# A change to a kernel

A Trainium2 kernel in Tile for eight cores. Each change is traced through the code before it is run; then its result is given, and at the end why.

## The inputs

From the reference program:

~~~python
kernel_name = 'mk_seq_postln_d1_jaxref_r8_ff2d49'
_drawn_inputs = setup_float32
def setup_float32(seed: int=0):
    np.random.seed(seed)
    _w = jnp.asarray
    def _L0_attn_setup():
        import jax, jax.numpy as jnp
        import numpy as np
        B, S, D = (2, 256, 256)
        H, G = (16, 4)
        HD = D // H
        KV = HD * G
        key = jax.random.key(0)
        ks = jax.random.split(key, 5)
        scale = 1.0 / np.sqrt(D)
        return {'x': jax.random.normal(ks[0], (B, S, D), dtype=jnp.float32), 'Wqkv': jax.random.normal(ks[1], (D, D + 2 * KV), dtype=jnp.float32) * scale, 'bqkv': jax.random.normal(ks[2], (D + 2 * KV,), dtype=jnp.float32) * 0.01, 'Wout': jax.random.normal(ks[3], (D, D), dtype=jnp.float32) * scale, 'bout': jax.random.normal(ks[4], (D,), dtype=jnp.float32) * 0.01}
    _L0_attn_in = _L0_attn_setup()
    def _L0_ffn_setup():
        import jax, jax.numpy as jnp
        import numpy as np
        GROUP_SIZE = 64
        def ternary_quant(w_fp32, g=GROUP_SIZE):
            w = w_fp32.astype(jnp.bfloat16)
            w_g = w.reshape(-1, g)
            scale = jnp.clip(jnp.mean(jnp.abs(w_g), axis=-1, keepdims=True), 1e-08, None)
            q = jnp.clip(jnp.round(w_g / scale), -1, 1)
            w_hat = (q * scale).reshape(w.shape)
            return w + jax.lax.stop_gradient(w_hat - w)
        def rms_norm(x):
            eps = jnp.finfo(x.dtype).eps.astype(jnp.float32)
            xf = x.astype(jnp.float32)
            inv = jax.lax.rsqrt(jnp.mean(xf * xf, axis=-1, keepdims=True) + eps)
            return (xf * inv).astype(x.dtype)
        key = jax.random.key(0)
        k1, k2, k3 = jax.random.split(key, 3)
        B, S, D = (2, 256, 256)
        H = 4 * D
        x = jax.random.normal(k1, (B, S, D), dtype=jnp.float32).astype(jnp.bfloat16)
        w_gate_up = jax.random.normal(k2, (2 * H, D), dtype=jnp.float32) * 0.02
        w_proj = jax.random.normal(k3, (D, H), dtype=jnp.float32) * 0.02
        return {'x': x, 'w_gate_up': w_gate_up, 'w_proj': w_proj}
    _L0_ffn_in = _L0_ffn_setup()
    _d = {'L0_attn_x': _L0_attn_in['x'], 'L0_attn_Wqkv': _L0_attn_in['Wqkv'], 'L0_attn_bqkv': _L0_attn_in['bqkv'], 'L0_attn_Wout': _L0_attn_in['Wout'], 'L0_attn_bout': _L0_attn_in['bout'], 'L0_ffn_w_gate_up': _L0_ffn_in['w_gate_up'], 'L0_ffn_w_proj': _L0_ffn_in['w_proj']}
    _x0 = _d['L0_attn_x']
    _d['L0_attn_x'] = jax.random.normal(jax.random.fold_in(jax.random.key(0), 1), (16, 256, 256), dtype=_x0.dtype)
    del _x0
    return _d
def setup_float32(seed=0):
    import zlib
    import numpy as np
    out = dict(_drawn_inputs(seed))
    spreads = {}
    factors = {'L0_attn_bqkv': 5.485, 'L0_attn_bout': 5.462}
    for name, (base, spread) in spreads.items():
        noise = np.random.default_rng([zlib.crc32(name.encode()), seed]).standard_normal(out[name].shape)
        drawn = base * np.exp(spread * noise) if base else spread * noise
        out[name] = jnp.asarray(drawn.astype(out[name].dtype))
    for name, factor in factors.items():
        out[name] = (out[name] * factor).astype(out[name].dtype)
    return out
def setup_inputs():
    return {k: jnp.asarray(v).astype(jnp.bfloat16) for k, v in setup_float32(0).items()}
~~~

## The kernel

This version passes the check below.

~~~python
from contextlib import ExitStack
from concourse import mybir, bass
from concourse.libnrt import ArmIdentity
from concourse.kernels.custom_comms.operand import get_peer_info
ALL = ("core_a", "core_b", "hbm")
BF = mybir.dt.bfloat16
F32 = mybir.dt.float32
ACT = mybir.ActivationFunctionType
ALU = mybir.AluOpType
AX = mybir.AxisListType
ET = mybir.EngineType
MAGIC = 12582912.0
ORDER = """
ident mset D D D D D D trx0 trx1 xe0 D wkp D xe1 wqp1 D bq K0 K1 qsA wqp0 V0 bps D bcol D qsB Ke0 trx3 qmA D
Ke1 Q0 xe3 Ve0 Q3 Qe00 Qe01 qmB K3 qrA V3 Qe31 S0 Ke3 S1 qrB E0 Q1 Qe30 qzB Ve3 V1 qzA trx2 E1 S2 Qe11 wTB
Qe10 D D E2 D Ve1 S3 xe2 wTA weB Q2 wsB E3 weA V2 S4 wsA Qe20 K2 PV00 Qe21 Ve2 E4 Ke2 S5 PV01 E5 S6 N0 D D D D
E6 D A0 S7 Ae0 PV10 E7 B0 S8 L0 D E8 PV11 S9 Lp0 N1 D E9 D S10 D A1 D D Ln0 Ae1 D PV20 E10 B1 C0 S11 L1 S12
E11 Ce0 G01 Lp1 E12 G00 Ln1 PV21 a01 C1 S13 a00 N2 S14 Ce1 D E13 m01 D G03 m00 A2 G02 a03 q01 E14 S15 m03 PV30
q00 D a02 D q03 G10 E15 m02 Ae2 D PV31 q02 v10 B2 a10 N3 G11 L2 A3 Lp2 Y0 Ae3 m10 a11 q10 Ln2 R0 m11 B3 i0 C2
q11 Y1 L3 ip0 Ce2 z0 Lp3 G20 R1 Ln3 a20 G22 v20 i1 zp0 C3 D a22 G21 Ce3 ip1 o0 m22 G30 m20 a21 z1 v21 G23 sd0
a30 q22 G31 q20 m21 a23 m30 G32 zp1 q21 m23 a31 G33 q30 o1 q23 Y2 v31 a33 sd1 m31 a32 m33 R2 m32 q31 q33 Y3
q32 i2 ip2 z2 R3 i3 ip3 zp2 z3 o2 sd2 zp3 o3 sd3
""".split()
ENG = dict(
Ae0="DVE", Ae1="DVE", Ae2="ACT", Ae3="ACT", Ce0="DVE", Ce1="ACT", Ce2="DVE", Ce3="DVE", Ke0="ACT", Ke1="DVE",
Ke2="DVE", Ke3="DVE", Ln0="ACT", Ln1="DVE", Ln2="ACT", Ln3="DVE", Qe00="DVE", Qe01="ACT", Qe10="DVE",
Qe11="DVE", Qe20="DVE", Qe21="DVE", Qe30="DVE", Qe31="ACT", Ve0="DVE", Ve1="DVE", Ve2="ACT", Ve3="DVE",
bcol="ACT", bq="ACT", m10="DVE", m20="Pool", m21="DVE", m31="Pool", o0="ACT", o1="ACT", o2="DVE", o3="DVE",
q00="DVE", q01="Pool", q02="Pool", q03="DVE", q10="Pool", q11="ACT", q20="DVE", q21="ACT", q22="ACT",
q23="DVE", q30="DVE", q31="ACT", q32="ACT", q33="DVE", qmA="Pool", qmB="Pool", qzA="DVE", qzB="Pool",
wkp="Pool", wqp0="ACT", wqp1="Pool", xe0="ACT", xe1="ACT", xe2="DVE", xe3="DVE")
CFG = dict(
mode0='t', nq0=4, late0=0, mode1='s', nq1=2, late1=1, mode2='s', nq2=4, late2=0, mode3='s', nq3=4, late3=0,
ev01=1, ev00=1, ev02=1, ev21=1, ev31=1, ev10=1, ev13=1, ev20=1, ev12=1)
def input_shard_spec():
    return {
        "L0_attn_x": (ALL, None, None),
        "L0_ffn_w_gate_up": (ALL, None),
        "L0_ffn_w_proj": (None, ALL),
    }
def kernel(tc, ins, outs):
    nc = tc.nc
    out = outs[0]
    x, wqkv, bqkv = ins["L0_attn_x"], ins["L0_attn_Wqkv"], ins["L0_attn_bqkv"]
    wout, bout = ins["L0_attn_Wout"], ins["L0_attn_bout"]
    wgu, wpj = ins["L0_ffn_w_gate_up"], ins["L0_ffn_w_proj"]
    phys = {ArmIdentity(k, n=128).logical: k for k in range(128)}
    p0 = ArmIdentity(phys[0], n=128).pa
    sum_incs = sum(get_peer_info(ArmIdentity(phys[r], n=128).pa, p0).peer_dma_mask.bit_count() for r in range(1, 8))
    with ExitStack() as es:
        cp = es.enter_context(tc.sbuf_pool(name="const", bufs=1))
        wk = es.enter_context(tc.sbuf_pool(name="work", bufs=2))
        ptp = es.enter_context(tc.sbuf_pool(name="pt", bufs=8))
        psc = es.enter_context(tc.psum_pool(name="psc", bufs=2))
        psb = es.enter_context(tc.psum_pool(name="psb", bufs=4))
        def T(shape, dt, name):
            return cp.tile(shape, dt, name=name)
        xs = T([128, 4, 256], BF, "xs")
        wq_raw = T([128, 2, 384], BF, "wq_raw")
        wl = T([128, 768], BF, "wl")
        brow = T([1, 384], BF, "brow")
        borow = T([1, 256], BF, "borow")
        wo = T([128, 2, 256], BF, "wo")
        ident = T([128, 128], BF, "ident")
        dz = T([128, 384], BF, "dz")
        wqp = T([128, 2, 16, 32], BF, "wqp")
        wkp = T([128, 2, 4, 32], BF, "wkp")
        ones_row = T([1, 128], BF, "ones_row")
        ones_col = T([128, 1], BF, "ones_col")
        mhalf = T([128, 1], F32, "mhalf")
        bqrow = T([1, 16, 32], BF, "bqrow")
        bkrow = T([1, 4, 32], BF, "bkrow")
        v1 = T([128, 4, 4, 17], BF, "v1")
        warm = T([128, 1], F32, "warm")
        bcol = T([128, 8], F32, "bcol")
        xT = T([128, 4, 2, 128], BF, "xT")
        kT = T([128, 4, 128], BF, "kT")
        qT = T([128, 4, 4, 128], BF, "qT")
        wall = T([128, 8, 768], BF, "wall")
        recv = T([128, 8, 4, 256], BF, "recv")
        wsend = T([128, 768], BF, "wsend")
        wabs = T([128, 12], F32, "wabs")
        wsc = T([128, 12], BF, "wsc")
        wrc = T([128, 12], F32, "wrc")
        wrt = T([128, 12, 64], BF, "wrt")
        wqz = T([128, 12, 64], BF, "wqz")
        cc = es.enter_context(tc.collective(replica_groups=[list(range(8))], shared_outs=[wall[:], recv[:]], sems=6))
        es.enter_context(tc.manual_schedule(engines={ET.PE, ET.Activation, ET.DVE, ET.Pool, ET.SP}))
        V = {"DVE": nc.vector, "Pool": nc.gpsimd}
        def copy(eng, out, in_):
            if eng == "ACT":
                nc.scalar.activation(out=out, in_=in_, func=ACT.Copy)
            else:
                V[eng].tensor_copy(out=out, in_=in_)
        flat3 = lambda t: t.rearrange("p a b -> p (a b)")
        xr = x[:, :, :].rearrange("b (j p) d -> p (b j) d", p=128)
        nc.sync.dma_start(out=xs[:, 0:2, :], in_=xr[:, 0:2, :])
        nc.scalar.dma_start(out=wq_raw[:], in_=wqkv[:, :].rearrange("(k p) n -> p k n", p=128))
        nc.sync.dma_start(out=brow[:], in_=bqkv[:].rearrange("(o n) -> o n", o=1))
        nc.sync.dma_start(out=wl[:, 0:512].rearrange("p (a d) -> p a d", a=2),
                          in_=wgu[:, :].rearrange("(a p) d -> p a d", p=128))
        nc.sync.dma_start(out=wl[:, 512:768].rearrange("p (a d) -> p a d", a=2),
                          in_=wpj[:, :].rearrange("(a p) d -> p a d", p=128))
        nc.sync.dma_start(out=xs[:, 2:4, :], in_=xr[:, 2:4, :])
        nc.sync.dma_start(out=wo[:], in_=wout[:, :].rearrange("(k p) n -> p k n", p=128))
        nc.sync.dma_start(out=borow[:], in_=bout[:].rearrange("(o n) -> o n", o=1))
        slots = {}
        def bank(name, shape, dt=F32):
            if name not in slots:
                slots[name] = psb.tile(shape, dt, name=name, tag="b")
            return slots[name]
        def pair(name):
            if name not in slots:
                slots[name] = psc.tile([128, 2, 512], F32, name=name, tag="sc")
            return slots[name]
        tasks = {}
        def task(name, fn, alloc=None):
            tasks[name] = (fn, alloc)
        def layer(name, alloc=None):
            def deco(fn):
                task(name, fn, alloc)
                return fn
            return deco
        @layer("ident")
        def _():
            nc.gpsimd.memset(ident[:], 1.0)
            nc.gpsimd.affine_select(out=ident[:], in_=ident[:], compare_op=ALU.is_equal, fill=0.0,
                                    base=0, pattern=[[-1, 128]], channel_multiplier=1)
        @layer("mset")
        def _():
            nc.vector.memset(warm[:], 0.0)
            nc.vector.memset(dz[:], 1.0)
            nc.vector.memset(bqrow[:], 0.0)
            nc.vector.memset(bkrow[:], 0.0)
            nc.vector.memset(bkrow[:, :, 16:17], 1.0)
            nc.vector.memset(ones_row[:], 1.0)
            nc.vector.memset(wqp[:, :, :, 16:32], 0.0)
            nc.vector.memset(wkp[:, :, :, 16:32], 0.0)
            nc.vector.memset(v1[:, :, :, 16:17], 1.0)
            nc.vector.memset(ones_col[:], 1.0)
            nc.vector.memset(mhalf[:], -0.5)
            nc.scalar.activation(out=warm[:], in_=warm[:], func=ACT.Exp)
        task("wkp", lambda e: copy(e, wkp[:, :, :, 0:16],
                                   wq_raw[:, :, 256:320].rearrange("p k (g d) -> p k g d", d=16)))
        for k in range(2):
            task(f"wqp{k}", lambda e, k=k: copy(e, wqp[:, k, :, 0:16],
                                                wq_raw[:, k, 0:256].rearrange("p (h d) -> p h d", d=16)))
        @layer("bq")
        def _(e):
            copy(e, bqrow[:, :, 0:16], brow[:, 0:256].rearrange("p (h d) -> p h d", d=16))
            copy(e, bkrow[:, :, 0:16], brow[:, 256:320].rearrange("p (h d) -> p h d", d=16))
        @layer("bps", lambda: bank("bps", [128, 512]))
        def _():
            bps = bank("bps", [128, 512])
            for c in range(4):
                nc.tensor.matmul(bps[:, c:c + 1], lhsT=flat3(bqrow[:, 4 * c:4 * c + 4, :]), rhs=ones_row[:, 0:1],
                                 start=True, stop=True)
            nc.tensor.matmul(bps[:, 4:5], lhsT=flat3(bkrow[:]), rhs=ones_row[:, 0:1], start=True, stop=True)
        task("bcol", lambda e: copy(e, bcol[:, 0:5], slots["bps"][:, 0:5]))
        def projections(u):
            tpn, kpn, qpn, vpn = f"tp{u}", f"kp{u}", f"qp{u}", f"vp{u}"
            @layer(f"trx{u}", lambda: bank(tpn, [128, 2, 128], BF))
            def _():
                tp = bank(tpn, [128, 2, 128], BF)
                for kc in range(2):
                    nc.tensor.transpose(tp[:, kc, :], xs[:, u, kc * 128:(kc + 1) * 128], ident[:])
            task(f"xe{u}", lambda e: copy(e, xT[:, u], slots[tpn][:]))
            @layer(f"K{u}", lambda: bank(kpn, [128, 512]))
            def _():
                kp = bank(kpn, [128, 512])
                for kc in range(2):
                    nc.tensor.matmul(kp[:, 0:128], lhsT=flat3(wkp[:, kc]), rhs=xT[:, u, kc, :],
                                     start=(kc == 0), stop=(kc == 1))
            @layer(f"Ke{u}")
            def _(e):
                if e == "ACT":
                    nc.scalar.activation(out=kT[:, u], in_=slots[kpn][:, 0:128], func=ACT.Identity, bias=bcol[:, 4:5])
                else:
                    nc.vector.tensor_scalar(out=kT[:, u], in0=slots[kpn][:, 0:128], scalar1=bcol[:, 4:5],
                                            scalar2=None, op0=ALU.add)
            @layer(f"Q{u}", lambda: bank(qpn, [128, 512]))
            def _():
                qp = bank(qpn, [128, 512])
                for c in range(4):
                    for kc in range(2):
                        nc.tensor.matmul(qp[:, c * 128:(c + 1) * 128], lhsT=flat3(wqp[:, kc, 4 * c:4 * c + 4, :]),
                                         rhs=xT[:, u, kc, :], start=(kc == 0), stop=(kc == 1))
            def q_evac(e, h):
                qp = slots[qpn]
                if e == "ACT":
                    for c in (2 * h, 2 * h + 1):
                        nc.scalar.activation(out=qT[:, u, c, :], in_=qp[:, c * 128:(c + 1) * 128], func=ACT.Identity,
                                             bias=bcol[:, c:c + 1])
                else:
                    nc.vector.tensor_tensor(
                        out=qT[:, u, 2 * h:2 * h + 2, :],
                        in0=qp[:, h * 256:(h + 1) * 256].rearrange("p (c t) -> p c t", c=2),
                        in1=bcol[:, 2 * h:2 * h + 2].unsqueeze(2).to_broadcast([128, 2, 128]), op=ALU.add)
            task(f"Qe{u}0", lambda e: q_evac(e, 0))
            task(f"Qe{u}1", lambda e: q_evac(e, 1))
            @layer(f"V{u}", lambda: bank(vpn, [128, 512]))
            def _():
                vp = bank(vpn, [128, 512])
                nc.tensor.matmul(vp[:, 0:64], lhsT=ones_row[:], rhs=brow[:, 320:384], start=True, stop=False)
                for kc in range(2):
                    nc.tensor.matmul(vp[:, 0:64], lhsT=xT[:, u, kc, :], rhs=wq_raw[:, kc, 320:384],
                                     start=False, stop=(kc == 1))
            task(f"Ve{u}", lambda e: copy(e, v1[:, u, :, 0:16], slots[vpn][:, 0:64].rearrange("p (g d) -> p g d", d=16)))
        def quant(h, g0, g1):
            n = g1 - g0
            G = slice(g0, g1)
            raw = wl[:].rearrange("p (g e) -> p g e", e=64)[:, G]
            bc = lambda t: t[:, G].unsqueeze(2).to_broadcast([128, n, 64])
            wtn = "wT" + h
            @layer("qs" + h)
            def _():
                nc.vector.tensor_reduce(out=wabs[:, G], in_=raw, axis=AX.X, op=ALU.add, apply_absolute_value=True)
                nc.vector.tensor_scalar(out=wsc[:, G], in0=wabs[:, G], scalar1=1.0 / 64, scalar2=1e-8,
                                        op0=ALU.mult, op1=ALU.max)
                nc.vector.reciprocal(out=wrc[:, G], in_=wsc[:, G])
            task("qm" + h, lambda e: V[e].tensor_tensor(out=wrt[:, G], in0=raw, in1=bc(wrc), op=ALU.mult))
            @layer("qr" + h)
            def _():
                nc.vector.tensor_scalar(out=wrt[:, G], in0=wrt[:, G], scalar1=MAGIC, scalar2=MAGIC,
                                        op0=ALU.add, op1=ALU.subtract)
                nc.vector.tensor_scalar(out=wrt[:, G], in0=wrt[:, G], scalar1=1.0, scalar2=-1.0,
                                        op0=ALU.min, op1=ALU.max)
            task("qz" + h, lambda e: V[e].tensor_tensor(out=wqz[:, G], in0=wrt[:, G], in1=bc(wsc), op=ALU.mult))
            @layer("wT" + h, lambda: bank(wtn, [128, n * 64], BF))
            def _():
                wt = bank(wtn, [128, n * 64], BF)
                wqf = wqz[:].rearrange("p g e -> p (g e)")
                for a in range(2):
                    if h == "A":
                        for kc in range(2):
                            nc.tensor.transpose(wt[:, kc * 256 + a * 128: kc * 256 + a * 128 + 128],
                                                wqf[:, a * 256 + kc * 128: a * 256 + kc * 128 + 128], ident[:])
                    else:
                        nc.tensor.transpose(wt[:, a * 128:(a + 1) * 128], wqf[:, 512 + a * 128: 640 + a * 128], ident[:])
            task("we" + h, lambda: nc.vector.tensor_copy(out=wsend[:, g0 * 64:g1 * 64], in_=slots[wtn][:]))
            @layer("ws" + h)
            def _():
                sem = cc.sems[0 if h == "A" else 5]
                dst, src = wall[:, :, g0 * 64:g1 * 64], wsend[:, g0 * 64:g1 * 64]
                inc = cc.remote_dma_broadcast_einops(dst, src, remote_sem=sem, repeat="R p f -> S p R f")
                cc.wait_inc(sem, inc, acquire=[dst])
        pts = {}
        def attention(i):
            u, gp, kb = i // 4, (i // 2) % 2, i % 2
            b = u // 2
            scn = f"sc{i}"
            @layer(f"S{i}", lambda: pair(scn))
            def _():
                sc = pair(scn)
                for k in range(2):
                    r = slice(32 * (2 * gp + k), 32 * (2 * gp + k) + 32)
                    nc.tensor.matmul(sc[:, k, :], lhsT=kT[r, 2 * b + kb, :], rhs=flat3(qT[r, u]), start=True, stop=True)
            @layer(f"E{i}")
            def _():
                pts[i] = ptp.tile([128, 2, 4, 128], BF, name="pt", tag="pt")
                nc.scalar.activation(out=pts[i][:].rearrange("p i c t -> p (i c t)"), in_=flat3(slots[scn][:]),
                                     func=ACT.Exp, scale=1.0 / 16)
            if kb == 1:
                pvn = f"pv{u}"
                @layer(f"PV{u}{gp}", (lambda: bank(pvn, [128, 16, 17])) if gp == 0 else None)
                def _():
                    pv = bank(pvn, [128, 16, 17])
                    for k in range(2):
                        for c in range(4):
                            for kk in range(2):
                                nc.tensor.matmul(pv[:, 4 * c + 2 * gp + k, :], lhsT=pts[4 * u + 2 * gp + kk][:, k, c, :],
                                                 rhs=v1[:, 2 * b + kk, 2 * gp + k, :], start=(kk == 0), stop=(kk == 1))
        def rsqrt_in(src, mul, eps, tag):
            r = wk.tile([128, 1], F32, name=tag, tag=tag)
            nc.vector.tensor_scalar(out=r[:], in0=src, scalar1=mul, scalar2=eps, op0=ALU.mult, op1=ALU.add)
            return r
        def pow_half(r):
            nc.gpsimd.tensor_tensor(out=r[:], in0=r[:], in1=mhalf[:], op=ALU.pow)
        def ln_stats(src, tag):
            st = wk.tile([128, 6], F32, name="st" + tag, tag="st" + tag)
            nc.vector.bn_stats(out=st[:], in_=src)
            mv = wk.tile([128, 2], F32, name="mv" + tag, tag="mv" + tag)
            nc.vector.bn_aggr(out=mv[:], in_=st[:])
            return mv, rsqrt_in(mv[:, 1:2], 1.0, 1e-5, "r" + tag)
        def ln_apply(e, dst, src, mv, r, tag):
            if e == "ACT":
                nmr = wk.tile([128, 1], F32, name="n" + tag, tag="n" + tag)
                nc.vector.tensor_scalar(out=nmr[:], in0=mv[:, 0:1], scalar1=r[:], scalar2=-1.0, op0=ALU.mult, op1=ALU.mult)
                nc.scalar.activation(out=dst, in_=src, func=ACT.Identity, scale=r[:], bias=nmr[:])
            else:
                nc.vector.tensor_scalar(out=dst, in0=src, scalar1=mv[:, 0:1], scalar2=r[:],
                                        op0=ALU.subtract, op1=ALU.mult)
        def post(u):
            otn, yn, xtn, y2n = f"ot{u}", f"y{u}", f"xt{u}", f"y2{u}"
            st = {}
            x1 = T([128, 256], BF, f"x1_{u}")
            x1T = T([128, 2, 128], BF, f"x1T_{u}")
            @layer(f"N{u}")
            def _():
                pv = slots[f"pv{u}"]
                rs = wk.tile([128, 16, 1], F32, name="rs", tag="rs")
                nc.vector.reciprocal(out=rs[:], in_=pv[:, :, 16:17])
                st["on"] = wk.tile([128, 16, 16], BF, name="on", tag="on")
                nc.vector.tensor_tensor(out=st["on"][:], in0=pv[:, :, 0:16], in1=rs[:].to_broadcast([128, 16, 16]),
                                        op=ALU.mult)
            @layer(f"A{u}", lambda: bank(otn, [128, 2, 128], BF))
            def _():
                ot = bank(otn, [128, 2, 128], BF)
                onf = st["on"][:].rearrange("p h d -> p (h d)")
                for k in range(2):
                    nc.tensor.transpose(ot[:, k, :], onf[:, k * 128:(k + 1) * 128], ident[:])
            @layer(f"Ae{u}")
            def _(e):
                st["oT"] = wk.tile([128, 2, 128], BF, name="oT", tag="oT")
                copy(e, st["oT"][:], slots[otn][:])
            @layer(f"B{u}", lambda: bank(yn, [128, 512]))
            def _():
                y = bank(yn, [128, 512])[:, 0:256]
                nc.tensor.matmul(y, lhsT=ident[:], rhs=xs[:, u, :], start=True, stop=False)
                nc.tensor.matmul(y, lhsT=ones_row[:], rhs=borow[:], start=False, stop=False)
                for k in range(2):
                    nc.tensor.matmul(y, lhsT=st["oT"][:, k, :], rhs=wo[:, k, :], start=False, stop=(k == 1))
            @layer(f"L{u}")
            def _():
                st["a"] = ln_stats(slots[yn][:, 0:256], "a")
            task(f"Lp{u}", lambda: pow_half(st["a"][1]))
            task(f"Ln{u}", lambda e: ln_apply(e, x1[:], slots[yn][:, 0:256], *st["a"], "a"))
            @layer(f"C{u}", lambda: bank(xtn, [128, 2, 128], BF))
            def _():
                xt = bank(xtn, [128, 2, 128], BF)
                for k in range(2):
                    nc.tensor.transpose(xt[:, k, :], x1[:, k * 128:(k + 1) * 128], ident[:])
            task(f"Ce{u}", lambda e: copy(e, x1T[:], slots[xtn][:]))
            mode, nq, late = CFG[f"mode{u}"], CFG[f"nq{u}"], CFG[f"late{u}"]
            w = 1024 // nq
            hT = T([128, 8, 128], BF, f"hT{u}")
            hs = T([128, 8, 128], BF, f"hs{u}")
            def ffn(h):
                gun = f"gu{u}{h}"
                hh = flat3(hT[:, h * 8 // nq:(h + 1) * 8 // nq, :])
                hq = flat3(hs[:, h * 8 // nq:(h + 1) * 8 // nq, :])
                p = {}
                def alloc():
                    if late:
                        t = pair(gun)
                        return t[:, 0, 0:w], t[:, 1, 0:w]
                    if nq == 2:
                        return bank(gun, [128, 512])[:], bank(gun + "u", [128, 512])[:]
                    t = bank(gun, [128, 512])
                    return t[:, 0:w], t[:, w:2 * w]
                @layer(f"G{u}{h}", lambda: (pair(gun) if late else bank(gun, [128, 512])))
                def _():
                    p["gu"] = alloc()
                    for dst, base in zip(p["gu"], (0, 4)):
                        for i in range(8 // nq):
                            c = h * 8 // nq + i
                            for k in range(2):
                                o = k * 256 + (c % 2) * 128
                                nc.tensor.matmul(dst[:, i * 128:(i + 1) * 128], lhsT=wall[:, base + c // 2, o:o + 128],
                                                 rhs=x1T[:, k, :], start=(k == 0), stop=(k == 1))
                @layer(f"a{u}{h}")
                def _():
                    if mode == "t":
                        p["s"] = wk.tile([128, 512], F32, name="th", tag="th")[:, 0:w]
                        nc.scalar.activation(out=p["s"], in_=p["gu"][0], func=ACT.Tanh, scale=0.5)
                    else:
                        p["s"] = wk.tile([128, 512], BF, name="sg", tag="sg")[:, 0:w]
                        nc.scalar.activation(out=p["s"], in_=p["gu"][0], func=ACT.Silu)
                @layer(f"v{u}{h}")
                def _():
                    p["v"] = wk.tile([128, 512], BF, name="uv", tag="uv")[:, 0:w]
                    nc.scalar.activation(out=p["v"], in_=p["gu"][1], func=ACT.Copy)
                @layer(f"m{u}{h}")
                def _(e="DVE"):
                    if mode == "t":
                        nc.vector.scalar_tensor_tensor(out=p["s"], in0=p["s"], scalar=1.0, in1=p["gu"][0],
                                                       op0=ALU.add, op1=ALU.mult)
                    V[e].tensor_tensor(out=hh, in0=p["s"], in1=p.get("v", p["gu"][1]), op=ALU.mult)
                @layer(f"q{u}{h}")
                def _(e):
                    if e == "ACT":
                        nc.scalar.activation(out=hq, in_=hh, func=ACT.Square)
                    else:
                        V[e].tensor_tensor(out=hq, in0=hh, in1=hh, op=ALU.mult)
            for h in range(nq):
                ffn(h)
            @layer(f"Y{u}", lambda: bank(y2n, [128, 512]))
            def _():
                y2 = bank(y2n, [128, 512])
                for c in range(8):
                    nc.tensor.matmul(y2[:, 0:256], lhsT=hT[:, c, :], rhs=wall[:, c, 512:768],
                                     start=(c == 0), stop=(c == 7))
            @layer(f"R{u}")
            def _():
                for c in range(8):
                    nc.tensor.matmul(slots[y2n][:, 256:257], lhsT=hs[:, c, :], rhs=ones_col[:],
                                     start=(c == 0), stop=(c == 7))
            @layer(f"i{u}")
            def _():
                st["i"] = rsqrt_in(slots[y2n][:, 256:257], 1.0 / 1024,
                                   1.1920929e-07 * (4.0 if mode == "t" else 1.0), "ri")
            task(f"ip{u}", lambda: pow_half(st["i"]))
            @layer(f"z{u}")
            def _():
                st["z"] = wk.tile([128, 256], F32, name="z", tag="z")
                nc.vector.scalar_tensor_tensor(out=st["z"][:], in0=slots[y2n][:, 0:256], scalar=st["i"][:],
                                               in1=x1[:], op0=ALU.mult, op1=ALU.add)
                st["b"] = ln_stats(st["z"][:], "b")
            task(f"zp{u}", lambda: pow_half(st["b"][1]))
            task(f"o{u}", lambda e: ln_apply(e, recv[:, 0, u, :], st["z"][:], *st["b"], "b"))
            @layer(f"sd{u}")
            def _():
                sem = cc.sems[1 + u]
                for arm in tc.SwitchCoreId([ET.Pool], n=128):
                    rank = arm.logical % 8
                    if rank == 0:
                        cc.wait_inc(sem, sum_incs, acquire=[recv[:, :, u, :]])
                    else:
                        peer = get_peer_info(arm.pa, ArmIdentity(phys[arm.logical - rank], n=128).pa)
                        cc.remote_dma(recv[:, rank, u, :], recv[:, 0, u, :], remote_sem=sem, pid=peer.peer_pid,
                                      routing_id=peer.peer_routing_id, dma_engine_mask=peer.peer_dma_mask)
                for arm in tc.SwitchCoreId([ET.SP], n=128):
                    if arm.logical % 8 == 0:
                        nc.sync.dma_start(out=outr[:, :, u, :], in_=recv[:, :, u, :])
        outr = out[:, :, :].rearrange("(r b) (j p) d -> p r (b j) d", r=8, p=128)
        for u in range(4):
            projections(u)
            post(u)
        quant("A", 0, 8)
        quant("B", 8, 12)
        for i in range(16):
            attention(i)
        PE_TASKS = ("trx", "K", "Q", "V", "S", "PV", "A", "B", "C", "G", "Y", "R", "wT", "bps")
        PE_SKIP = ("Ke", "Qe", "Ve", "Ae", "Ce")
        is_pe = lambda n: n == "D" or (n.startswith(PE_TASKS) and not n.startswith(PE_SKIP))
        for k, n in enumerate(ORDER):
            if n == "D":
                nxt = next((m for m in ORDER[k + 1:] if m != "D" and is_pe(m)), None)
                alloc = tasks[nxt][1] if nxt else None
                if alloc:
                    t = alloc()
                    ap = t[:]
                    if len(ap.shape) == 3:
                        ap = flat3(ap)
                    if ap.dtype == BF:
                        for j in range(2):
                            nc.tensor.transpose(ap[:, j * 128:(j + 1) * 128], ident[:], ident[:])
                    else:
                        nc.tensor.matmul(ap[:, 0:256], lhsT=dz[:, 0:128], rhs=dz[:, 128:384], start=True, stop=True)
                continue
            fn = tasks[n][0]
            if n in ENG:
                fn(ENG[n])
            else:
                fn()
~~~

## The check

Each version is built for the chip and then run in the instruction-level simulator with its race detector on. The run must end, and the outputs must be finite and agree with the reference within bounds. A version can fail by a data race, a semaphore race, a deadlock, NaN or inf, wrong values, a read of memory that it has not written, or a refusal by the build. The simulator fills memory that was never written with NaN and refuses most reads of bytes that still belong to an earlier tile. Tile gives a tile its slot at its first write; tiles of one tag take their slots in the order in which the code first writes them, while other ready work may be reordered; a deadlock over slots is found when the kernel is built.

## Change 1, to the kernel above

~~~diff
--- before.py
+++ after.py
@@ -11,27 +11,26 @@
 ET = mybir.EngineType
 MAGIC = 12582912.0
 ORDER = """
-ident mset D D D D D D trx0 trx1 xe0 D wkp D xe1 wqp1 D bq K0 K1 qsA wqp0 V0 bps D bcol D qsB Ke0 trx3 qmA D
-Ke1 Q0 xe3 Ve0 Q3 Qe00 Qe01 qmB K3 qrA V3 Qe31 S0 Ke3 S1 qrB E0 Q1 Qe30 qzB Ve3 V1 qzA trx2 E1 S2 Qe11 wTB
-Qe10 D D E2 D Ve1 S3 xe2 wTA weB Q2 wsB E3 weA V2 S4 wsA Qe20 K2 PV00 Qe21 Ve2 E4 Ke2 S5 PV01 E5 S6 N0 D D D D
-E6 D A0 S7 Ae0 PV10 E7 B0 S8 L0 D E8 PV11 S9 Lp0 N1 D E9 D S10 D A1 D D Ln0 Ae1 D PV20 E10 B1 C0 S11 L1 S12
-E11 Ce0 G01 Lp1 E12 G00 Ln1 PV21 a01 C1 S13 a00 N2 S14 Ce1 D E13 m01 D G03 m00 A2 G02 a03 q01 E14 S15 m03 PV30
-q00 D a02 D q03 G10 E15 m02 Ae2 D PV31 q02 v10 B2 a10 N3 G11 L2 A3 Lp2 Y0 Ae3 m10 a11 q10 Ln2 R0 m11 B3 i0 C2
-q11 Y1 L3 ip0 Ce2 z0 Lp3 G20 R1 Ln3 a20 G22 v20 i1 zp0 C3 D a22 G21 Ce3 ip1 o0 m22 G30 m20 a21 z1 v21 G23 sd0
-a30 q22 G31 q20 m21 a23 m30 G32 zp1 q21 m23 a31 G33 q30 o1 q23 Y2 v31 a33 sd1 m31 a32 m33 R2 m32 q31 q33 Y3
-q32 i2 ip2 z2 R3 i3 ip3 zp2 z3 o2 sd2 zp3 o3 sd3
+ident mset wkp wqp1 D D D D D D D D trx0 xe0 trx1 xe1 D D K0 wqp0 V1 bq bps Ve1 Q0 qsA bcol Ke0 Qe00 K1 Q1
+Qe10 Qe01 D S0 Qe11 trx3 xe3 E0 S2 E2 trx2 qmA qrA Ke1 V0 D D S7 E7 xe2 Q2 S4 E4 Ve0 qzA wTA weA wsA V2 S1 E1
+Qe20 Qe21 Q3 Qe30 Qe31 K3 S3 E3 S5 Ke3 PV00 K2 qsB S6 Ke2 PV01 E5 Ve2 E6 qmB N0 V3 S9 E9 PV10 qrB A0 S11 E11
+Ae0 PV11 Ve3 N1 B0 L0 S8 E8 D A1 Ae1 S15 D D B1 E15 qzB wTB S10 S12 Lp0 Ln0 C0 PV20 E10 PV21 Ce0 E12 weB S13
+E13 G00 L1 Lp1 Ln1 C1 wsB S14 E14 N2 A2 Ae2 Ce1 G03 a03 B2 L2 PV30 PV31 G10 N3 G02 m03 A3 Ae3 a00 Lp2 Ln2 C2
+v00 m00 Ce2 q00 G01 a01 B3 L3 Lp3 m01 a02 q03 m02 Ln3 v10 G11 a11 q02 G21 a10 m10 G20 v20 q01 v11 a20 G23 a23
+v23 m23 Y0 R0 i0 ip0 a21 C3 Ce3 m21 G22 a22 v22 m22 q23 q21 G30 z0 m20 m11 q11 G31 Y1 a30 m30 q30 q10 R1 i1
+a31 m31 q31 zp0 o0 q20 q22 Y2 ip1 R2 i2 ip2 Y3 R3 z1 i3 ip3 zp1 z2 zp2 z3 o2 zp3 o3 o1 sd1 sd3 sd2 sd0
 """.split()
 ENG = dict(
-Ae0="DVE", Ae1="DVE", Ae2="ACT", Ae3="ACT", Ce0="DVE", Ce1="ACT", Ce2="DVE", Ce3="DVE", Ke0="ACT", Ke1="DVE",
-Ke2="DVE", Ke3="DVE", Ln0="ACT", Ln1="DVE", Ln2="ACT", Ln3="DVE", Qe00="DVE", Qe01="ACT", Qe10="DVE",
-Qe11="DVE", Qe20="DVE", Qe21="DVE", Qe30="DVE", Qe31="ACT", Ve0="DVE", Ve1="DVE", Ve2="ACT", Ve3="DVE",
-bcol="ACT", bq="ACT", m10="DVE", m20="Pool", m21="DVE", m31="Pool", o0="ACT", o1="ACT", o2="DVE", o3="DVE",
-q00="DVE", q01="Pool", q02="Pool", q03="DVE", q10="Pool", q11="ACT", q20="DVE", q21="ACT", q22="ACT",
-q23="DVE", q30="DVE", q31="ACT", q32="ACT", q33="DVE", qmA="Pool", qmB="Pool", qzA="DVE", qzB="Pool",
-wkp="Pool", wqp0="ACT", wqp1="Pool", xe0="ACT", xe1="ACT", xe2="DVE", xe3="DVE")
+Ae0="DVE", Ae1="DVE", Ae2="DVE", Ae3="DVE", Ce0="ACT", Ce1="DVE", Ce2="DVE", Ce3="DVE", Ke0="ACT", Ke1="DVE",
+Ke2="DVE", Ke3="DVE", Ln0="DVE", Ln1="DVE", Ln2="ACT", Ln3="DVE", Qe00="DVE", Qe01="ACT", Qe10="DVE",
+Qe11="DVE", Qe20="DVE", Qe21="DVE", Qe30="DVE", Qe31="DVE", Ve0="DVE", Ve1="ACT", Ve2="DVE", Ve3="DVE",
+bcol="DVE", bq="DVE", m00="Pool", m10="DVE", m11="DVE", m20="DVE", m22="Pool", m23="DVE", o0="ACT", o1="ACT",
+o2="DVE", o3="DVE", q00="ACT", q01="Pool", q02="Pool", q03="Pool", q10="ACT", q11="DVE", q20="ACT", q21="DVE",
+q22="ACT", q23="ACT", q30="DVE", q31="DVE", qmA="Pool", qmB="Pool", qzA="DVE", qzB="Pool", wkp="Pool",
+wqp0="Pool", wqp1="ACT", xe0="DVE", xe1="DVE", xe2="DVE", xe3="DVE")
 CFG = dict(
-mode0='t', nq0=4, late0=0, mode1='s', nq1=2, late1=1, mode2='s', nq2=4, late2=0, mode3='s', nq3=4, late3=0,
-ev01=1, ev00=1, ev02=1, ev21=1, ev31=1, ev10=1, ev13=1, ev20=1, ev12=1)
+mode0='s', nq0=4, late0=0, mode1='s', nq1=2, late1=1, mode2='s', nq2=4, late2=0, mode3='s', nq3=2, late3=1,
+ev00=1, ev20=1, ev11=1, ev23=1, ev10=1, ev22=1)
 def input_shard_spec():
     return {
         "L0_attn_x": (ALL, None, None),
@@ -49,8 +48,8 @@
     sum_incs = sum(get_peer_info(ArmIdentity(phys[r], n=128).pa, p0).peer_dma_mask.bit_count() for r in range(1, 8))
     with ExitStack() as es:
         cp = es.enter_context(tc.sbuf_pool(name="const", bufs=1))
-        wk = es.enter_context(tc.sbuf_pool(name="work", bufs=2))
-        ptp = es.enter_context(tc.sbuf_pool(name="pt", bufs=8))
+        wk = es.enter_context(tc.sbuf_pool(name="work", bufs=6))
+        ptp = es.enter_context(tc.sbuf_pool(name="pt", bufs=10))
         psc = es.enter_context(tc.psum_pool(name="psc", bufs=2))
         psb = es.enter_context(tc.psum_pool(name="psb", bufs=4))
         def T(shape, dt, name):
@@ -262,9 +261,9 @@
                                      func=ACT.Exp, scale=1.0 / 16)
             if kb == 1:
                 pvn = f"pv{u}"
-                @layer(f"PV{u}{gp}", (lambda: bank(pvn, [128, 16, 17])) if gp == 0 else None)
+                @layer(f"PV{u}{gp}", (lambda: bank(pvn, [128, 512])) if gp == 0 else None)
                 def _():
-                    pv = bank(pvn, [128, 16, 17])
+                    pv = bank(pvn, [128, 512])[:, 0:272].rearrange("p (h e) -> p h e", e=17)
                     for k in range(2):
                         for c in range(4):
                             for kk in range(2):
@@ -297,7 +296,7 @@
             x1T = T([128, 2, 128], BF, f"x1T_{u}")
             @layer(f"N{u}")
             def _():
-                pv = slots[f"pv{u}"]
+                pv = slots[f"pv{u}"][:, 0:272].rearrange("p (h e) -> p h e", e=17)
                 rs = wk.tile([128, 16, 1], F32, name="rs", tag="rs")
                 nc.vector.reciprocal(out=rs[:], in_=pv[:, :, 16:17])
                 st["on"] = wk.tile([128, 16, 16], BF, name="on", tag="on")
@@ -437,7 +436,10 @@
             if n == "D":
                 nxt = next((m for m in ORDER[k + 1:] if m != "D" and is_pe(m)), None)
                 alloc = tasks[nxt][1] if nxt else None
-                if alloc:
+                if nxt and nxt.startswith(("PV", "R")) and not alloc:
+                    spare = slots[f"pv{nxt[2]}" if nxt[0] == "P" else f"y2{nxt[1]}"]
+                    nc.tensor.matmul(spare[:, 272:512], lhsT=dz[:, 0:128], rhs=dz[:, 128:368], start=True, stop=True)
+                elif alloc:
                     t = alloc()
                     ap = t[:]
                     if len(ap.shape) == 3:
~~~

### Trace

1. Hunks in order.
 - `ORDER`: all tasks are reissued; `v00 v11 v22 v23` are new, `G32`/`G33` and their companions go, and the four `sd` tasks move to the end.
 - `ENG`: engines are reassigned, among them `m00` and `m22` to Pool and `bq`, `bcol` to DVE.
 - `CFG`: `mode0='s'`, and layer 3 gets `nq3=2, late3=1`, so `gu30`/`gu31` use tag `sc`.
 - `work` bufs go 2 to 6, `pt` bufs 8 to 10.
 - `pv{u}` becomes [128,512] F32 viewed as 16x17, in `PV` and in `N`.
 - `D` gets a branch that writes columns 272:512 of an open bank.

2. Space. A `pt` tile is 2*4*128*2 = 2048 bytes, so ten take 20 KiB. The large `work` tags (`sg`, `uv`, `z` at 1 KiB, `on`, `oT` at 512 bytes) times six are about 24 KiB, plus small ones. The constants, led by `recv` 16 KiB and `wall` 12 KiB, are under 80 KiB. The total is far below 208 KiB. PSUM stays at 2*2 + 4 = 8 banks; 512 F32 is exactly one bank.

3. The `pv` view. `[:, 0:272].rearrange("p (h e) -> p h e", e=17)` gives 16*17 = 272, the same layout in writer and reader. Each 17-column group runs kk=0 with start and then kk=1 at once, so a bank-wide clear by the next group finds the earlier group complete.

4. The new `D` branch. Does any `D` stand before a `PV` or `R`? The PE tasks after the D runs are `trx0`, `K0`, `S0`, `S7`, `A1` and `B1`. All have an alloc, so the branch is never taken. For `S0` and `S7`, `pair` returns a 3D F32 tile, flattened, with columns 0:256 written by a K=128 matmul; the S matmul then overwrites with start=True. `dz` and `ident` are written by `mset` and `ident` first.

5. Producers, early part. `xe0 xe1` precede `K0 V1`; both `wqp` precede `Q0`; `bq` precedes `bps`, and `bcol` precedes `Ke0 Qe00`. `S7` reads kT[1] and qT[1]: `Ke1`, `Qe10`, `Qe11` are earlier. `S9` reads kT[3], qT[2]: `Ke3`, `Qe20`, `Qe21` are earlier. `S8` reads kT[2], after `Ke2`. `S15` needs `Ke3`, `Qe30`, `Qe31`, all done. `PV00` takes pts 0,1 and v1 blocks 0,1 after `E0 E1 Ve0 Ve1`; `PV20` takes 8,9 after `E8 E9 Ve2 Ve3`; `PV31` takes 14,15 after `E14 E15`.

6. Tag `b`, four slots, first half. tp0 and tp1 close at their `xe`. Then kp0, vp1, bps are live (3); `Ve1` closes one, qp0 makes 3 again. After `bcol` and `Ke0`, kp1 and qp1 join qp0: 3. At `V0`, tp2 and vp0. At `K2`, vp2, pv0, kp2. At `A0`, vp3, pv1, ot0. None needs a fifth.

7. Tag `b`, the tight stretch. After `Ln0`, y1 and wtB are live; `C0` adds xt0 and `PV20` adds pv2: four, allowed. `Ce0` and `weB` close two before `G00`. Later `PV30` finds gu00, gu03, y2: pv3 is the fourth. `G10` uses tag `sc`. `N3` closes pv3, `G02` takes the fourth slot, then `A3` wants one. Is one free by then? `m03` stands before `A3` and is gu03's last reader; on DVE it follows `N3`, which needs only `PV31`, already issued. The cycle does not form.

8. Tag `b`, end. After `Ln3` the earlier banks are closed. gu21, gu20; then gu21, gu23; then gu21, y20, xt3; then y20, gu22. The last three are y21, y22, y23. The maximum stays at four throughout.

9. Tag `sc`, two slots. `S5` and `S6` are both open, sc3 having closed at `E3`. `S10 S12` follow `E15`; `S13` follows `E12`. `G10`, `G11` hold both after `E14`. `G30` needs a slot: gu10's readers are `v10` and `a10`, since `m10` takes `p["v"]`; both precede. `G31` takes gu11's slot after `a11 v11`.

10. Tag `pt`. Write order is 0,2,7,4,1,3,5,6,9,11, filling ten. The eleventh, `E8`, comes after `PV00`, `PV01`, `PV10` and `PV11` released eight. The remaining five (15,10,12,13,14) fit: seven free, and `PV20`/`PV21` release more.

11. Layer 0 in mode `s`. `th` is unused; `m00` skips the scalar step and multiplies `sg` by `uv`. The eps factor is chosen by the same mode, 4.0 to 1.0, matching a h no longer doubled. `sg` has 12 tiles and `uv` six; each `sg` meets its `m` well within six later ones.

12. Can Pool touch PSUM? The Trainium skill's PSUM page bars GpSimd from PSUM. `m00` has `v00` before it and `m22` has `v22`, so `p.get("v", ...)` yields SBUF. Pool's `wkp`, `wqp0`, `qmA`, `qmB`, `qzB`, `q01`–`q03` read SBUF only. `m30`, `m31`, `m21`, `m01`–`m03` have no `v`, but run on the default DVE with a single PSUM input.

13. Layer 3 late. `w = 1024//2 = 512`; `t[:,0,0:w]`, `t[:,1,0:w]` are one bank each, and `8//nq = 4` chunks fill 512 columns. `hh` covers four chunks, 512 elements. `Ce3` precedes `G30`. Every task with a required `e` has an `ENG` key, including `q30`, `q31`; `q32`, `q33` no longer exist.

14. Tail. `Y0` follows m00–m03 and `wsB`; `R0` follows q00–q03. `R1` follows `q10 q11`; `Y2` follows m20–m23; `R2` follows q20–q23; `Y3`/`R3` follow m30, m31, q30, q31. `R`'s start clears bits in y2's bank, but `Y` has finished its sums; data stay. Each `i, ip, z, zp, o` chain is in order.

15. Communication. Could moving `sd` make waits meet wrong increments? `sem = cc.sems[1 + u]` is separate per u, and sems 0 and 5 serve the weights. Every core issues `sd1 sd3 sd2 sd0`, so Pool on rank 0 waits for sends that no peer withholds. Each `o{u}` write precedes its `sd{u}`. `weA` and `weB` precede their sends, and the order of the sends is the same on all cores.

16. Weighing. No operand, slot or producer fault was found. The riskiest new access is `A3` taking a slot with four banks in use, closed by `m03` standing before it. The forecast is a pass; the residual doubt lies in the builder's handling of the full-slot stretches.

Verdict before the run: it passes the check (chance of passing: 88 in 100).

### Result

The version passed the check.

## Why change 1 passed

A near version deadlocked:

~~~text
concourse.bass_interp.DeadlockException: Deadlock detected!
Tile sg_785 (needed by I-786, InstActivation from kernel.py::367) is waiting for a slot of tag 'sg' (without tag= or offset=, a tile's tag is its name) of pool 'work' (bufs=2); all of that tag's slots are held by sg_745, sg_774.
Tile gu22_817 (needed by I-818, InstMatmult from kernel.py::358) is waiting for a slot of tag 'b' of pool 'psb' (bufs=4); all of that tag's slots are held by gu21_748, gu23_776, xt3_812, y20_790.
If the tiles on a line above must be live at the same time, raise bufs= for their tag or give some of them another tag.
[cut]
~~~

From that version to this one:

~~~diff
--- before.py
+++ after.py
@@ -49,6 +49,6 @@
     with ExitStack() as es:
         cp = es.enter_context(tc.sbuf_pool(name="const", bufs=1))
-        wk = es.enter_context(tc.sbuf_pool(name="work", bufs=2))
-        ptp = es.enter_context(tc.sbuf_pool(name="pt", bufs=8))
+        wk = es.enter_context(tc.sbuf_pool(name="work", bufs=6))
+        ptp = es.enter_context(tc.sbuf_pool(name="pt", bufs=10))
         psc = es.enter_context(tc.psum_pool(name="psc", bufs=2))
         psb = es.enter_context(tc.psum_pool(name="psb", bufs=4))
~~~

The place that could most easily have broken is tag `sg` around `a11 … m11`. `ORDER` reads `G11 a11 q02 G21 a10 m10 G20 v20 q01 v11 a20 G23 a23 v23 m23 … a21 C3 Ce3 m21 G22 … m20 m11`. The tiles of `a11` and `a20` live until `m11` and `m20`, so `a23` needs a third slot.

With `name="work", bufs=2` none exists. The numbers in the message place these tiles in `ORDER`: `sg_745` stands just before `gu21_748`, so it is `a11`; `sg_774` stands just before `gu23_776`, so it is `a20`; `sg_785` lies between `gu23_776` and `y20_790`, so it is `a23`. On DVE, `m20` and `m11` come behind `m23`, which reads what `a23` would write: a cycle.

The `b` line of the message follows from it. `a21` queues behind `a23` on ACT, and `Ce3` behind `m23` on DVE. So `gu21_748`, `gu23_776`, `xt3_812` and `y20_790` stay held and `gu22_817` finds no bank.

`bufs=6` breaks it: by `ORDER` at most three `sg` tiles are live at once. `uv` also needs three (`v20`, `v11`, `v23`). The message does not name `pt`, and its eight slots would suffice by `ORDER`; each `bufs` edit alone was not run. The message shows only which tiles hold the slots; that a slot stays held until its tile's last access is how Tile frees slots.

On a chip. No chip run of this version is shown, and a pass in the simulator leaves that open.

The trace in hindsight. Step 11 decides it, but barely argues it. It names the right tag, yet "well within six later ones" counts tiles written and not tiles live: five `sg` tiles (`a10 a20 a23 a21 a22`) follow `a11` before `m11`, but at most three are live at once, so six slots leave three spare.

Step 16 calls `A3` the "riskiest new access"; the near version's run shows it was `a23`.

Step 15 is false in "Pool on rank 0 waits for sends": `cc.wait_inc` here holds no engine; the output DMA on SP, reading `recv`, waits.

The bank counts of steps 6 to 8 recount correctly, but assume `a23` can proceed. The pass settles the doubt over full-slot stretches in the build.

To carry over. When a reorder moves an elementwise step far behind its activation, count the live tiles of each work tag at every later write, and check whether the releasing instruction queues behind a reader of the blocked tile.
